# A change to a kernel

A Trainium2 kernel in raw Bass. Each change is traced through the code before it is run; then its result is given, and at the end why.

## The inputs

The reference program's inputs, by name, type and shape:

~~~text
x: float32 [8, 256, 160]
ctx_2048: float32 [8, 512, 256]
L0_xattn_Wq: float32 [160, 160]
L0_xattn_Wk: float32 [160, 256]
L0_xattn_Wv: float32 [160, 256]
L0_xattn_Wk_ip: float32 [160, 256]
L0_xattn_Wv_ip: float32 [160, 256]
L0_xattn_Wo: float32 [160, 160]
L0_xattn_bo: float32 [160]
L1_xattn_a1_wq: float32 [160, 1280]
L1_xattn_a1_wk: float32 [160, 1280]
L1_xattn_a1_wv: float32 [160, 1280]
L1_xattn_a1_wo: float32 [1280, 160]
L1_xattn_a1_bo: float32 [160]
L1_xattn_a2_wq: float32 [160, 1280]
L1_xattn_a2_wk: float32 [256, 1280]
L1_xattn_a2_wv: float32 [256, 1280]
L1_xattn_a2_wo: float32 [1280, 160]
L1_xattn_a2_bo: float32 [160]
L1_xattn_ff_w1: float32 [160, 1280]
L1_xattn_ff_b1: float32 [1280]
L1_xattn_ff_w2: float32 [640, 160]
L1_xattn_ff_b2: float32 [160]
L1_xattn_ln1_g: float32 [160]
L1_xattn_ln1_b: float32 [160]
L1_xattn_ln2_g: float32 [160]
L1_xattn_ln2_b: float32 [160]
L1_xattn_ln3_g: float32 [160]
L1_xattn_ln3_b: float32 [160]
~~~

## The kernel

This version passes the check below. Parts that the changes do not touch are left out, as marked.

~~~python
import numpy as np
import concourse.bass as bass
from concourse import mybir
from contextlib import ExitStack
FP32 = mybir.dt.float32
FP32R = mybir.dt.float32r
BF16 = mybir.dt.bfloat16
ALU = mybir.AluOpType
ACT = mybir.ActivationFunctionType
AX = mybir.AxisListType
B, SQ, C = 8, 256, 160
SK, CC = 512, 256
TEXT = 77
HEADS = 20
D0 = C // HEADS
D1 = 64
INNER = HEADS * D1
FF = 4 * C
P = 128
QT = SQ // P
REST = C - P
# ... lines 22 to 27 stand in the diff
CTX_TERMS = [(0, 0, P), (1, 1, P), (2, 0, P), (3, 1, P), (0, 2, P), (1, 3, P)]
def wait(eng, sem, value):
    if isinstance(value, int) and value <= 0:
        return
    eng.wait_ge(sem, value)
def over_batches(eng, body):
    body(0)
    with eng.Fori(1, B - 1) as b:
        body(b)
# ... lines 37 to 60 stand in the diff
class LayerNorm:
    def __init__(self, nc, ctx, tag, xs, ident, n_terms, gains, bias_rows, psum):
        sb = lambda name, shape, dt: ctx.enter_context(nc.sbuf_tensor(f"{tag}_{name}", shape, dt))
        sem = lambda name: ctx.enter_context(nc.semaphore(f"{tag}_{name}"))
        self.nc, self.xs, self.ident, self.nt, self.gains, self.rows, self.psum = (
            nc, xs, ident, n_terms, gains, bias_rows, psum)
        self.stats = sb("stats", [P, QT, 6], FP32)
        self.mv = sb("mv", [P, QT, 2], FP32)
        self.var = sb("var", [P, QT], FP32)
        self.aggregated = sb("aggregated", [P, 1], FP32)
# ... lines 71 to 77 stand in the diff
        self.rstd_ready = sem("rstd_ready")
        self.xhat_ready = sem("xhat_ready")
        self.biased = sem("biased")
        self.t_ready = sem("t_ready")
        self.n32_ready = sem("n32_ready")
        self.n_hi = sem("n_hi")
        self.n_ready = sem("n_ready")
    def pool_setup(self, pool):
        self.nc.gpsimd.memset(self.half[:], -0.5).then_inc(self.half_set, 1)
        pool.wait_ge(self.half_set, 1)
    def dve_stats(self, dve, m):
        nc = self.nc
        for qt in range(QT):
            last = nc.vector.bn_stats(self.stats[:, qt], self.xs[:, m, qt])
# ... lines 92 to 98 left out
        nc.vector.tensor_scalar(self.var[:], self.mv[:, :, 1], EPS, None, ALU.add).then_inc(self.var_ready, 1)
    def pool_rstd(self, pool, m):
        pool.wait_ge(self.var_ready, m + 1)
        self.nc.gpsimd.tensor_tensor(self.rstd[:], self.var[:], self.half[:], ALU.pow).then_inc(self.rstd_ready, 1)
    def dve_xhat(self, dve, m):
        nc = self.nc
        dve.wait_ge(self.rstd_ready, m + 1)
        for qt in range(QT):
            scalars = (self.mv[:, qt, 0:1], self.rstd[:, qt:qt + 1])
            nc.vector.tensor_scalar(self.xhat[:, qt, 0:C], self.xs[:, m, qt], *scalars, ALU.subtract, ALU.mult)
            for r in range(1, 3):
                last = nc.vector.tensor_scalar(self.xhat[:, qt, P + r * REST:P + (r + 1) * REST],
                                               self.xs[:, m, qt, P:C], *scalars, ALU.subtract, ALU.mult)
        last.then_inc(self.xhat_ready, 1)
        dve.wait_ge(self.xhat_ready, m + 1)
        nc.vector.tensor_tensor(self.xs[:, m], self.xs[:, m], self.rows, ALU.add).then_inc(self.biased, 1)
    def pe_transpose(self, pe, m):
        nc = self.nc
        pe.wait_ge(self.xhat_ready, m + 1)
        for qt in range(QT):
            nc.tensor.transpose(self.psum[:, qt * P:(qt + 1) * P], self.xhat[:, qt, 0:P], self.ident)
        for qt in range(QT):
            last = nc.tensor.transpose(self.psum[0:EXT, SQ + qt * P:SQ + (qt + 1) * P],
                                       self.xhat[:, qt, P:P + EXT], self.ident)
        last.then_inc(self.t_ready, 1)
    def dve_n32(self, dve, m):
# ... lines 125 to 146 stand in the diff
    KB = KT // 2
    NB = 2 * KB
    NS = 2 * QT if cross else 2
    KSLOTS = 4 if cross else 3
    K_TERMS = CTX_TERMS if cross else N_TERMS
    SCALE = float(D1) ** -0.5
    total = PAIRS * B
    with ExitStack() as ctx:
        sb = lambda name, shape, dt: ctx.enter_context(nc.sbuf_tensor(f"{tag}_{name}", shape, dt))
        ps = lambda name, shape: ctx.enter_context(nc.psum_tensor(f"{tag}_{name}", shape, FP32))
        sem = lambda name: ctx.enter_context(nc.semaphore(f"{tag}_{name}"))
        wq = sb("wq", [P, 3, INNER], FP32R)
        wk = sb("wk", [P, KSLOTS, INNER], FP32R)
        wv = sb("wv", [P, KSLOTS, INNER], FP32R)
        wo = sb("wo", [P, PAIRS, C], FP32)
        gains = sb("gains", [P, 4], FP32)
        bo_rows = sb("bo_rows", [P, QT, C], FP32)
        ones = sb("ones", [P, D1], FP32)
        nt = sb("nt", [P, 3, SQ], FP32R)
        q1 = sb("q1", [P, BUFS, 2, SQ], FP32R)
        k1 = sb("k1", [P, BUFS, 2, NK], FP32R)
        q2 = sb("q2", [P, BUFS, 2, SQ], FP32R)
# ... lines 169 to 192 stand in the diff
        v_ready, v_copied = sem("v_ready"), sem("v_copied")
        score_ready, max_done = sem("score_ready"), sem("max_done")
        max_turned, max_placed, rows_set = sem("max_turned"), sem("max_placed"), sem("rows_set")
# ... lines 196 to 199 left out
        ln = LayerNorm(nc, ctx, f"{tag}_ln", xs, ident, nt, gains, bo_rows[:], py)
        pieces = n_weight_pieces(dram["wq"], dram["wq_ext"], wq)
        if cross:
            for w, src in ((wk, dram["wk"]), (wv, dram["wv"])):
                for half in range(2):
                    pieces.append((src[half], P, w[:, half, :], w[:, 2 + half, :], (0, P)))
# ... lines 206 to 212 stand in the diff
            for t in range(PAIRS, PAIRS + 5):
                body(B - 1, t)
        def has_output(b, t):
            return t in (HALF + 3, PAIRS + 3) or (t == 3 and runs(b, t, PAIRS))
        def outputs(b, t):
            return 2 * b + {3: 0, HALF + 3: 1, PAIRS + 3: 2}[t]
        v_banks = [(pb, k_split, 2), (pa, q_split, 1)] if cross else [(pa, q_split, 1)]
        own = [slice(h * D1, (h + 1) * D1) for h in range(2)]
        other = [slice((1 - h) * D1, (2 - h) * D1) for h in range(2)]
        extra = [slice((1 - h) * D1, (1 - h) * D1 + 2) for h in range(2)]
        block = ctx.enter_context(nc.Block())
        @block.sync
# ... lines 225 to 234 stand in the diff
                    sp.dma_start(ct32[:], ctx_t[b]).then_inc(ctx_in, 16)
        @block.tensor
        def _(pe):
            mm = nc.tensor.matmul
            def score(b, t, i):
# ... lines 240 to 246 left out
                if cross:
# ... lines 248 to 266 left out
            def queries(b, t):
                g = PAIRS * b + t
                if t == 0 and cross:
                    pe.wait_ge(ln.n_ready, b + 1)
                if t % 2 == 1:
                    pe.wait_ge(v_copied, KB * (HALF * b + t // 2 + 1))
# ... lines 273 to 278 left out
            def keys(b, t, part):
                g = PAIRS * b + t
                if part == 0:
                    if t == 0:
                        pe.wait_ge(c_ready if cross else ln.n_ready, b + 1)
                    wait(pe, k_split, 2 * g)
                    if cross and t % 2 == 1:
                        pe.wait_ge(v_copied, KB * (HALF * b + t // 2) + 1)
                half = len(K_TERMS) // 2
                for i in range(part * half, (part + 1) * half):
                    ws, xs_, rows = K_TERMS[i]
# ... lines 290 to 328 left out
            def step(b, t):
# ... lines 330 to 345 left out
                if runs(b, t, 1):
# ... lines 347 to 349 left out
                    if runs(b, t, 0) and t == 7 and not is_last(b):
                        pe.wait_ge(ln.n32_ready, b + 2)
                    for qt in range(QT):
                        last = nc.tensor.transpose(py[0:2, qt * P:(qt + 1) * P], negmax[:, (t - 1) % 2, qt, :], ident)
                    last.then_inc(max_turned, 1)
                if runs(b, t, 0) and t == 6 and not is_last(b):
                    pe.wait_ge(max_placed, g)
# ... lines 357 to 367 stand in the diff
        def _(act):
            def hi_ctx(m):
                act.wait_ge(ctx_in, 16 * (m + 1))
                nc.scalar.activation(ct[:, 0:2], ct32[:], ACT.Copy).then_inc(c_hi, 1)
            def exp(b, t, n):
# ... lines 373 to 376 left out
                nc.scalar.activation(probs[:, par, h, 2 * kb:2 * kb + 2, :],
                                     pst[:, n % 2, :].rearrange("p (k q) -> p k q", k=2),
                                     ACT.Exp, scale=SCALE).then_inc(exp_done, 1)
            def step(b, t):
                g, buf = PAIRS * b + t, t % BUFS
                for n in range(NB):
                    if runs(b, t, 2):
                        exp(b, t, n)
                    if runs(b, t, 0) and n == NB // 2 - 1:
                        act.wait_ge(k_ready, g + 1)
                        for h in range(2):
                            nc.scalar.activation(k2[own[h], buf, h, :], pb[own[h], 0:NK], ACT.Copy).then_inc(k_hi, 1)
                        for h in range(2):
                            act.wait_ge(k_hi, 2 * g + h + 1)
                            nc.scalar.activation(k1[own[h], buf, h, :], k2[own[h], buf, h, :].bitcast(FP32),
                                                 ACT.Copy).then_inc(k_copied, 1)
                        if t == PAIRS - 1 and cross and not is_last(b):
                            hi_ctx(b + 1)
                if runs(b, t, 0):
                    act.wait_ge(q_ready, g + 1)
                    for h in range(2):
                        nc.scalar.activation(q1[own[h], buf, h, :], pa[own[h], 0:SQ], ACT.Copy).then_inc(q_hi, 1)
                    for h in range(2):
                        act.wait_ge(q_hi, 2 * g + h + 1)
                        nc.scalar.activation(q1[other[h], buf, h, :], q1[own[h], buf, h, :].bitcast(FP32),
                                             ACT.Copy).then_inc(q_copied, 1)
                if runs(b, t, 1):
                    act.wait_ge(max_turned, g)
                    for h in range(2):
                        last = nc.scalar.activation(q2[extra[h], (t - 1) % BUFS, h, :], py[0:2, 0:SQ], ACT.Copy)
                    last.then_inc(max_placed, 1)
                if runs(b, t, 0):
                    if t % 2 == 0:
                        for kb in range(KB):
                            act.wait_ge(v_ready, KB * (HALF * b + t // 2) + kb + 1)
                            nc.scalar.activation(v[:, 2 * kb:2 * kb + 2, t * P:t * P + 256],
                                                 v_banks[kb][0][:].rearrange("p (k c) -> p k c", k=2),
# ... lines 414 to 429 stand in the diff
        def _(dve):
            def lo_ctx(m):
                dve.wait_ge(c_hi, m + 1)
                nc.vector.tensor_tensor(ct[:, 2:4], ct32[:], ct[:, 0:2].bitcast(FP32),
                                        ALU.subtract).then_inc(c_ready, 1)
            def key_low(b, t, h):
                if runs(b, t, 0):
                    dve.wait_ge(k_hi, 2 * (PAIRS * b + t) + h + 1)
                    nc.vector.tensor_tensor(k1[other[h], t % BUFS, h, :], pb[own[h], 0:NK],
                                            k2[own[h], t % BUFS, h, :].bitcast(FP32), ALU.subtract).then_inc(k_split, 1)
            def step(b, t):
                g, buf = PAIRS * b + t, t % BUFS
                if runs(b, t, 4):
                    g4, slot = g - 4, (t - 4) % HALF
                    if slot == 0 and (t == HALF + 4 or runs(b, t, PAIRS)):
# ... lines 445 to 449 left out
                    nc.vector.tensor_tensor(ot[:, slot, :], pv[:, 0:SQ], recip[:], ALU.mult).then_inc(ot_ready, 1)
                if runs(b, t, 1):
                    g1, par = g - 1, (t - 1) % 2
                    for i in range(NS):
                        dve.wait_ge(score_ready, NS * g1 + i + 1)
                        if cross:
                            h, qt = i // QT, i % QT
                            out, src = negmax[:, par, qt, h:h + 1], pscore[:, i % 2, :]
                        else:
                            out, src = negmax[:, par, :, i], pscore[:, i % 2, :].rearrange("p (q k) -> p q k", q=QT)
                        nc.vector.tensor_reduce(out, src, AX.X, ALU.max, negate=True).then_inc(max_done, 1)
# ... lines 461 to 470 left out
                if runs(b, t, 0):
                    for h in range(2):
                        dve.wait_ge(q_hi, 2 * g + h + 1)
                        last = nc.vector.tensor_tensor(q2[own[h], buf, h, :], pa[own[h], 0:SQ],
                                                       q1[own[h], buf, h, :].bitcast(FP32), ALU.subtract)
                    last.then_inc(q_split, 1)
                if has_output(b, t):
                    m = b if t == HALF + 3 else (B - 1 if t >= PAIRS else b - 1)
                    dve.wait_ge(y_ready, outputs(b, t))
                    dve.wait_ge(ln.biased, m + 1)
                    nc.vector.tensor_tensor(xs[:, m], xs[:, m], py[:, 0:QT * C].rearrange("p (q c) -> p q c", q=QT),
                                            ALU.add).then_inc(y_taken, 1)
                if runs(b, t, 0) and not is_last(b):
                    if t == 2:
                        ln.dve_stats(dve, b + 1)
                    if t == 4:
                        ln.dve_xhat(dve, b + 1)
                    if t == 6:
                        ln.dve_n32(dve, b + 1)
# ... lines 490 to 503 stand in the diff
        def _(pool):
            def key_sums(b, t, h):
# ... lines 506 to 509 left out
                src = probs[:, par, h]
                if cross:
                    wait(pool, sum_ready, 2 * g2 + h)
                    nc.gpsimd.tensor_tensor(half_sum[:, h], src[:, 0:2], src[:, 2:4], ALU.add).then_inc(half_done, 1)
                    wait(pool, half_done, 2 * g2 + h + 1)
                    src = half_sum[:, h]
                nc.gpsimd.tensor_tensor(key_sum[:, par, h], src[:, 0], src[:, 1], ALU.add).then_inc(sum_ready, 1)
            def step(b, t):
                for h in range(2):
                    if runs(b, t, 2):
# ... lines 520 to 535 stand in the diff
    STEPS = 2 * GROUPS
    TURNS = B // 2
    SCALE = float(D0) ** -0.5
    total = GROUPS * B
    WIDE = GROUPS * P
    with ExitStack() as ctx:
        sb = lambda name, shape, dt: ctx.enter_context(nc.sbuf_tensor(f"{tag}_{name}", shape, dt))
        ps = lambda name, shape: ctx.enter_context(nc.psum_tensor(f"{tag}_{name}", shape, FP32))
        sem = lambda name: ctx.enter_context(nc.semaphore(f"{tag}_{name}"))
        wq = sb("wq", [P, 3, WIDE], FP32R)
        wk = sb("wk", [P, 4, WIDE], FP32R)
        wk_ip = sb("wk_ip", [P, 4, WIDE], FP32R)
# ... lines 548 to 554 stand in the diff
        is_text, is_ip = marks[:, 8:9], marks[:, 9:10]
        text_row, ip_row = marks[:, 10:11], marks[:, 11:12]
        pick = sb("pick", [P, P], FP32)
        x32 = sb("x32", [P, 2, SQ], FP32)
        nt = sb("nt", [P, 3, SQ], FP32R)
# ... lines 560 to 564 left out
        qm = sb("qm", [P, GROUPS, GROUP, SQ], FP32R)
        k4 = sb("k4", [P, GROUPS, SK], FP32R)
        v = sb("v", [P, 2, KT, HEADS, ROWS], FP32)
        negmax = sb("negmax", [P, 2, QT, GROUP, ROWS], FP32)
        probs = sb("probs", [P, 2, GROUP, KT, SQ], FP32)
        sums = sb("sums", [P, 2, SQ], FP32)
        recip = sb("recip", [P, SQ], FP32)
        ot = sb("ot", [P, GROUPS, SQ], FP32)
# ... lines 573 to 580 stand in the diff
        q4_done, qm_ready, k4_ready = sem("q4_done"), sem("qm_ready"), sem("k4_ready")
        v_ready, v_copied = sem("v_ready"), sem("v_copied")
        score_ready, max_done = sem("score_ready"), sem("max_done")
# ... lines 584 to 586 left out
        recip_done, ot_ready = sem("recip_done"), sem("ot_ready")
        biased, y_ready, y_taken = sem("biased"), sem("y_ready"), sem("y_taken")
        pieces = n_weight_pieces(dram["wq"], dram["wq_ext"], wq)
# ... lines 590 to 596 stand in the diff
            for t in range(STEPS):
                step(0, t)
            with eng.Fori(1, TURNS - 1) as a:
# ... lines 600 to 603 left out
        def new_batch(a, t):
            if t % GROUPS != GROUPS - 1 or (isinstance(a, int) and STEPS * a + t >= total - 1):
                return None
            return 2 * a + t // GROUPS + 1
# ... lines 608 to 618 stand in the diff
                sp.dma_start(ct32[:], ctx_t[b]).then_inc(ctx_in, 16)
        @block.tensor
        def _(pe):
            mm = nc.tensor.matmul
            def score(a, t, i):
                g1, buf, j, qt = STEPS * a + t - 1, (t - 1) % GROUPS, i // QT, i % QT
# ... lines 625 to 631 left out
            def turned_scores(a, t, n):
                g2, buf, j, kb = STEPS * a + t - 2, (t - 2) % GROUPS, n // (KT // 2), n % (KT // 2)
# ... lines 634 to 641 left out
            def project(out, w, rows_cols, acts, terms, which):
                for i in which:
                    ws, xs_, rows = terms[i]
                    last = mm(out, w[0:rows, ws, rows_cols], acts(xs_, rows), start=i == 0, stop=i == len(terms) - 1)
                return last
            def projections(a, t, n):
                g, u = STEPS * a + t, t % GROUPS
                b, cols = 2 * a + t // GROUPS, slice(u * P, (u + 1) * P)
                if n == 0:
                    if u == 0:
                        pe.wait_ge(in_ready, b + 1)
                    if u == 3:
                        pe.wait_ge(v_copied, KT * (b + 1))
# ... lines 655 to 669 left out
            def weighted_sums(a, t, kt):
                g3, par, u3 = STEPS * a + t - 3, (t - 3) % 2, (t - 3) % GROUPS
                vb = (t - 3) // GROUPS % 2
                if kt == 0:
                    if u3 == 0:
                        wait(pe, v_copied, KT * ((2 * a + t // GROUPS if t < STEPS else B - 1) + 1))
# ... lines 676 to 682 left out
            def step(a, t):
# ... lines 684 to 686 left out
                for n in range(NB):
# ... lines 688 to 702 left out
                    if n == 5 and runs(a, t, 4):
                        g4, par = g - 4, t % 2
                        if (t - 4) % GROUPS == 0:
                            wait(pe, y_taken, 2 * a + (t - 4) // GROUPS)
# ... lines 707 to 710 left out
                if runs(a, t, 1):
# ... lines 712 to 714 left out
                    for qt in range(QT):
                        last = nc.tensor.transpose(pb[:, qt * P:(qt + 1) * P],
                                                   negmax[:, (t - 1) % 2, qt].rearrange("p j r -> p (j r)"), ident)
                    last.then_inc(max_turned, 1)
                if runs(a, t, 0) and u == 2:
                    b = 2 * a + t // GROUPS
                    pe.wait_ge(q4_done, g + 1)
                    for kt in range(KT):
                        if kt == 1:
                            pe.wait_ge(max_placed, GROUP * g)
                        if kt >= 2:
                            pe.wait_ge(v_copied, KT * b + kt - 1)
                        for i, (ws, xs_, rows) in enumerate(CTX_TERMS):
                            last = mm((pa, pb)[kt % 2][:, 0:2 * C], ct[0:rows, xs_, kt * P:(kt + 1) * P],
                                      wv[0:rows, ws, :], start=i == 0, stop=i == len(CTX_TERMS) - 1)
# ... lines 730 to 736 stand in the diff
            def hi_inputs(m, part):
                if part == 0:
                    act.wait_ge(x_in, 16 * (m + 1))
                    nc.scalar.activation(nt[:, 0], x32[:, 0], ACT.Copy)
                    nc.scalar.activation(nt[0:EXT, 2], x32[0:EXT, 1], ACT.Copy).then_inc(in_hi, 1)
                    return
                act.wait_ge(ctx_in, 16 * (m + 1))
                nc.scalar.activation(ct[:, part - 1], ct32[:, part - 1], ACT.Copy).then_inc(in_hi, 1)
            def exp(a, t, n):
                g2, par, j, kb = STEPS * a + t - 2, t % 2, n // (KT // 2), n % (KT // 2)
# ... lines 747 to 749 left out
                nc.scalar.activation(probs[:, par, j, 2 * kb:2 * kb + 2, :],
# ... lines 751 to 757 left out
            def step(a, t):
# ... lines 759 to 778 left out
                if runs(a, t, 1):
                    act.wait_ge(max_turned, g)
                    for j in range(GROUP):
                        rows = slice(j * ROWS, j * ROWS + 2)
                        nc.scalar.activation(qm[rows, (t - 1) % GROUPS, j, :], pb[rows, 0:SQ],
                                             ACT.Copy).then_inc(max_placed, 1)
                if runs(a, t, 3):
# ... lines 786 to 788 left out
                    nc.scalar.activation(sums[:, par, :], pv[:, 0:SQ], ACT.Copy).then_inc(sums_copied, 1)
                if runs(a, t, 0) and u == 2:
                    b, vb = 2 * a + t // GROUPS, t // GROUPS
                    for kt in range(KT):
                        act.wait_ge(v_ready, KT * b + kt + 1)
                        src = (pa, pb)[kt % 2]
                        heads = lambda i: src[:, i * C:(i + 1) * C].rearrange("p (h d) -> p h d", d=D0)
                        ip = v[:, vb, kt, :, D0:2 * D0]
                        if kt == 0:
                            nc.scalar.activation(v[:, vb, 0, :, 0:D0], heads(0), ACT.Copy, scale=is_text)
                            last = nc.scalar.activation(ip, heads(1), ACT.Copy, scale=is_ip)
                        else:
                            last = nc.scalar.activation(ip, heads(1), ACT.Copy)
                        last.then_inc(v_copied, 1)
            act.wait_ge(small_in, 64)
# ... lines 804 to 810 stand in the diff
            def lo_inputs(m, part):
                dve.wait_ge(in_hi, 3 * m + part + 1)
                minus = lambda out, x, hi: nc.vector.tensor_tensor(out, x, hi.bitcast(FP32), ALU.subtract)
                if part == 0:
                    minus(nt[:, 1], x32[:, 0], nt[:, 0])
                    minus(nt[2 * REST:EXT, 2], x32[2 * REST:EXT, 1], nt[2 * REST:EXT, 2])
                else:
                    last = minus(ct[:, 1 + part], ct32[:, part - 1], ct[:, part - 1])
                    if part == 2:
                        last.then_inc(in_ready, 1)
            def maximum(a, t, i):
                g1, par, j, qt = STEPS * a + t - 1, (t - 1) % 2, i // QT, i % QT
                dve.wait_ge(score_ready, NS * g1 + i + 1)
                for s, keys in enumerate((slice(0, TEXT), slice(TEXT, SK))):
# ... lines 825 to 827 left out
            def step(a, t):
# ... lines 829 to 831 left out
                for i in range(NS):
                    if runs(a, t, 1):
                        maximum(a, t, i)
                    if i == 2 and runs(a, t, 0):
# ... lines 836 to 838 left out
                        fuse(out=k4[:, buf, 0:TEXT], in0=pa[:, SQ:SQ + TEXT], scalar=k_lo,
                             in1=k_signed[:, 0:TEXT].bitcast(FP32), op0=ALU.mult, op1=ALU.add).then_inc(q4_done, 1)
                    if i == 3 and runs(a, t, 5) and (t - 5) % GROUPS == GROUPS - 1:
                        m = 2 * a + (t - 5) // GROUPS
                        nc.vector.tensor_tensor(xs[:, m], xs[:, m], bo_rows[:], ALU.add).then_inc(biased, 1)
                        dve.wait_ge(biased, m + 1)
                        dve.wait_ge(y_ready, m + 1)
                        nc.vector.tensor_tensor(xs[:, m], xs[:, m],
                                                pd[:, 0:QT * C].rearrange("p (q c) -> p q c", q=QT),
                                                ALU.add).then_inc(y_taken, 1)
                    if i == 4 and runs(a, t, 0):
                        dve.wait_ge(b_rounded, g + 1)
                        fuse(out=k4[:, buf, TEXT:SK], in0=pb[:, TEXT:SK], scalar=k_lo,
                             in1=k_signed[:, TEXT:SK].bitcast(FP32), op0=ALU.mult, op1=ALU.add).then_inc(k4_ready, 1)
                    if i >= 5 and new_batch(a, t) is not None:
                        lo_inputs(new_batch(a, t), i - 5)
                if runs(a, t, 4):
                    g4, par, u4 = g - 4, t % 2, (t - 4) % GROUPS
# ... lines 857 to 860 left out
                    nc.vector.tensor_tensor(ot[:, u4, :], sums[:, par, :], recip[:], ALU.mult).then_inc(ot_ready, 1)
            dve.wait_ge(small_in, 64)
            dve.wait_ge(v_cleared, 1)
            for vb in range(2):
                nc.vector.memset(v[:, vb, 1:KT, :, 3 * D0:4 * D0], 1.0)
                for s in range(2):
                    cols = slice((2 + s) * D0, (3 + s) * D0)
                    last = nc.vector.tensor_scalar(v[:, vb, 0, :, cols], v[:, vb, 0, :, cols],
                                                   marks[:, 8 + s:9 + s], None, ALU.add)
# ... lines 870 to 883 stand in the diff
        ps = lambda name, shape: ctx.enter_context(nc.psum_tensor(f"{tag}_{name}", shape, FP32))
        sem = lambda name: ctx.enter_context(nc.semaphore(f"{tag}_{name}"))
        w1 = sb("w1", [P, 3, 2 * FF], FP32R)
        w2 = sb("w2", [P, FT, C], FP32)
# ... lines 888 to 912 stand in the diff
            sp.wait_ge(stored, 16 * B)
        @block.tensor
        def _(pe):
            mm = nc.tensor.matmul
            def batch(b):
                pe.wait_ge(ln.n_ready, b + 1)
                for i in range(FT):
                    wait(pe, hidden_ready, FT * (b - 1) + i + 1)
                    for s in range(2):
                        cols = slice((s * FT + i) * P, (s * FT + i + 1) * P)
                        for k, (ws, xs_, rows) in enumerate(N_TERMS):
                            last = mm(ph[:, i, s * SQ:(s + 1) * SQ], w1[0:rows, ws, cols], nt[0:rows, xs_, :],
                                      start=k == 0, stop=k == len(N_TERMS) - 1)
                    last.then_inc(h_ready, 1)
                if not is_last(b):
                    ln.pe_transpose(pe, b + 1)
# ... lines 929 to 932 left out
                        last = mm(py[:, qt * C:(qt + 1) * C], hidden[:, i, qt * P:(qt + 1) * P], w2[:, i, :],
                                  start=i == 0, stop=i == FT - 1)
# ... lines 935 to 941 stand in the diff
            def batch(b):
                for i in range(FT):
                    act.wait_ge(h_ready, FT * b + i + 1)
                    nc.scalar.activation(gate[:, i, :], ph[:, i, SQ:2 * SQ], ACT.Gelu,
# ... lines 946 to 952 stand in the diff
        @block.vector
        def _(dve):
            def batch(b):
                if not is_last(b):
                    ln.dve_stats(dve, b + 1)
                    ln.dve_xhat(dve, b + 1)
                for i in range(FT):
                    dve.wait_ge(gelu_done, FT * b + i + 1)
                    nc.vector.scalar_tensor_tensor(out=hidden[:, i, :], in0=ph[:, i, 0:SQ], scalar=b1[:, i:i + 1],
                                                   in1=gate[:, i, :], op0=ALU.add,
                                                   op1=ALU.mult).then_inc(hidden_ready, 1)
                if not is_last(b):
                    ln.dve_n32(dve, b + 1)
                    ln.dve_lo(dve, b + 1)
                dve.wait_ge(y_ready, b + 1)
                dve.wait_ge(ln.biased, b + 1)
                nc.vector.tensor_tensor(xs[:, b], xs[:, b], py[:, 0:QT * C].rearrange("p (q c) -> p q c", q=QT),
                                        ALU.add).then_inc(y_taken, 1)
            dve.wait_ge(small_in, 64)
# ... lines 972 to 978 stand in the diff
        def _(pool):
            ln.pool_setup(pool)
            ln.pool_rstd(pool, 0)
            with pool.Fori(1, B) as b:
                ln.pool_rstd(pool, b)
def build(nc, t, out):
# ... lines 985 to 990 stand in the diff
            def _(sp):
                sp.dma_start(ident[:], t["ident"]).then_inc(inputs_in, 16)
# ... lines 993 to 1002 stand in the diff
    main = lambda w: w[:P]
    ext = lambda w: np.concatenate([w[P:]] * 3)
    rows = lambda bias: np.broadcast_to(bias, (P, QT, C))
    by_tile = lambda w: w.reshape(-1, P, w.shape[-1]).transpose(1, 0, 2)
    arrays = {"ident": np.eye(P, dtype=np.float32),
              "x": x.reshape(B, QT, P, C).transpose(0, 2, 1, 3),
              "ctx_t": ctx.transpose(0, 2, 1).reshape(B, 2, P, SK).transpose(0, 2, 1, 3)}
    x_t = x.transpose(0, 2, 1)
    both = np.zeros((B, P, 2, SQ), np.float32)
    both[:, :, 0] = x_t[:, :P]
    both[:, :EXT, 1] = np.concatenate([x_t[:, P:]] * 3, axis=1)
    arrays["x_t"] = both
    repeat = lambda w: np.broadcast_to(w.reshape(-1, HEADS, 1, D0), (w.shape[0], HEADS, 4, D0)).reshape(w.shape[0], -1)
    w0 = {k: inputs[f"L0_xattn_{k}"].T for k in ("Wq", "Wk", "Wv", "Wk_ip", "Wv_ip", "Wo")}
    wq = repeat(w0["Wq"])
# ... lines 1018 to 1029 left out
    wo = np.zeros((GROUPS, GROUP, 4, D0, C), np.float32)
# ... lines 1031 to 1036 left out
    def gains(n):
        g, b = inputs[f"L1_xattn_{n}_g"], inputs[f"L1_xattn_{n}_b"]
        out = np.zeros((P, 4), np.float32)
        out[:, 0], out[:, 1] = g[:P], b[:P]
        out[:EXT, 2], out[:EXT, 3] = np.concatenate([g[P:]] * 3), np.concatenate([b[P:]] * 3)
        return out
    for a, n in (("a1", "ln1"), ("a2", "ln2")):
        w = {k: inputs[f"L1_xattn_{a}_{k}"] for k in ("wq", "wk", "wv", "wo", "bo")}
        layers[a] = {"wq": main(w["wq"]), "wq_ext": ext(w["wq"]), "wo": by_tile(w["wo"]),
                     "bo_rows": rows(w["bo"]), "gains": gains(n)}
# ... lines 1047 to 1051 left out
    w1 = inputs["L1_xattn_ff_w1"]
    layers["ff"] = {"w1": main(w1), "w1_ext": ext(w1), "w2": by_tile(inputs["L1_xattn_ff_w2"]),
                    "b1": inputs["L1_xattn_ff_b1"].reshape(-1, P).T, "b2_rows": rows(inputs["L1_xattn_ff_b2"]),
                    "gains": gains("ln3")}
# ... lines 1056 to 1078 left out
~~~

## The check

Each version is built for the chip and then run in the instruction-level simulator with its race detector on. The run must end, and the outputs must be finite and agree with the reference within bounds. A version can fail by a data race, a semaphore race, a deadlock, NaN or inf, wrong values, a read of memory that it has not written, or a refusal by the build. The simulator fills memory that was never written with NaN and refuses most reads of bytes that still belong to an earlier tile.

## Change 1, to the kernel above

~~~diff
--- before.py
+++ after.py
@@ -22,6 +22,7 @@
 EXT = 3 * REST
 PAIRS = HEADS // 2
 HALF = PAIRS // 2
+DVE_PIECES, POOL_PIECES = (1, 2, 3, 5), (0, 4)
 BUFS = 5
 EPS = 1e-5
 N_TERMS = [(0, 0, P), (1, 0, P), (0, 1, P), (2, 2, EXT)]
@@ -37,24 +38,42 @@
     body(B - 1)
 def is_last(b):
     return isinstance(b, int) and b == B - 1
-def split_weights(nc, sems, staging, pieces):
-    loaded, rounded, done = sems
-    def load(sp):
-        for k, (src, rows, _, _, _) in enumerate(pieces):
-            wait(sp, done, k - 1)
-            sp.dma_start(staging[0:rows, k % 2, 0:src.shape[1]], src).then_inc(loaded[k % 2], 16)
-    def high(act):
+class Weights:
+    def __init__(self, nc, ctx, tag, raw, width, n_pieces, one_by_one):
+        sem = lambda name: ctx.enter_context(nc.semaphore(f"{tag}_{name}"))
+        self.nc, self.raw, self.width = nc, raw, width
+        self.one_by_one, self.n_pieces = one_by_one, n_pieces
+        self.loaded = [sem(f"loaded{k}") for k in range(n_pieces if one_by_one else 1)]
+        self.rounded = sem("rounded")
+        self.done = sem("w_done")
+    def place(self, k, rows, cols):
+        r0, r1 = rows
+        return self.raw[r0:r1, k * self.width:k * self.width + cols]
+    def load(self, sp, sources):
+        for k, (src, rows) in enumerate(sources):
+            arrived = self.loaded[k if self.one_by_one else 0]
+            sp.dma_start(self.place(k, (0, rows), src.shape[1]), src).then_inc(arrived, 16)
+    def high(self, act, pieces):
         for k, (src, rows, hi, _, _) in enumerate(pieces):
-            act.wait_ge(loaded[k % 2], 16 * (k // 2 + 1))
-            nc.scalar.activation(hi, staging[0:rows, k % 2, 0:src.shape[1]], ACT.Copy).then_inc(rounded, 1)
-    def low(dve):
-        for k, (src, rows, hi, lo, lo_rows) in enumerate(pieces):
-            r0, r1 = lo_rows
-            dve.wait_ge(rounded, k + 1)
+            if self.one_by_one:
+                act.wait_ge(self.loaded[k], 16)
+            elif k == 0:
+                act.wait_ge(self.loaded[0], 16 * self.n_pieces)
+            self.nc.scalar.activation(hi, self.place(k, (0, rows), src.shape[1]), ACT.Copy).then_inc(self.rounded, 1)
+    def low(self, eng, tensor_tensor, pieces, which):
+        for k in which:
+            src, rows, hi, lo, lo_rows = pieces[k]
+            eng.wait_ge(self.rounded, k + 1)
             minus = lo if lo_rows != (0, rows) else hi
-            nc.vector.tensor_tensor(lo, staging[r0:r1, k % 2, 0:src.shape[1]], minus.bitcast(FP32),
-                                    ALU.subtract).then_inc(done, 1)
-    return load, high, low
+            tensor_tensor(lo, self.place(k, lo_rows, src.shape[1]), minus.bitcast(FP32),
+                          ALU.subtract).then_inc(self.done, 1)
+def weight_sources(dram, ext_of, halves_of):
+    out = []
+    for name in ext_of:
+        out += [(dram[name], P), (dram[name + "_ext"], EXT)]
+    for name in halves_of:
+        out += [(dram[name][half], P) for half in range(2)]
+    return out
 def n_weight_pieces(src_main, src_ext, slots):
     return [(src_main, P, slots[:, 0, :], slots[:, 1, :], (0, P)),
             (src_ext, EXT, slots[0:EXT, 2, :], slots[REST:2 * REST, 2, :], (REST, 2 * REST))]
@@ -71,7 +90,7 @@
         self.rstd = sb("rstd", [P, QT], FP32)
         self.half = sb("half", [P, QT], FP32)
         self.xhat = sb("xhat", [P, QT, P + EXT], FP32)
-        self.n32 = sb("n32", [P, 2, SQ], FP32)
+        self.n32 = [sb("n32", [P, SQ], FP32), sb("n32_ext", [EXT, SQ], FP32)]
         self.half_set = sem("half_set")
         self.stats_chain = sem("stats_chain")
         self.var_ready = sem("var_ready")
@@ -125,22 +144,22 @@
         nc = self.nc
         dve.wait_ge(self.t_ready, m + 1)
         g, gains = self.gains, nc.vector.tensor_scalar
-        gains(self.n32[:, 0], self.psum[:, 0:SQ], g[:, 0:1], g[:, 1:2], ALU.mult, ALU.add)
-        gains(self.n32[0:EXT, 1], self.psum[0:EXT, SQ:2 * SQ], g[0:EXT, 2:3], g[0:EXT, 3:4],
+        gains(self.n32[0][:], self.psum[:, 0:SQ], g[:, 0:1], g[:, 1:2], ALU.mult, ALU.add)
+        gains(self.n32[1][:], self.psum[0:EXT, SQ:2 * SQ], g[0:EXT, 2:3], g[0:EXT, 3:4],
               ALU.mult, ALU.add).then_inc(self.n32_ready, 1)
     def act_hi(self, act, m):
         nc = self.nc
         act.wait_ge(self.n32_ready, m + 1)
-        nc.scalar.activation(self.nt[:, 0], self.n32[:, 0], ACT.Copy)
-        nc.scalar.activation(self.nt[0:EXT, 2], self.n32[0:EXT, 1], ACT.Copy).then_inc(self.n_hi, 1)
+        nc.scalar.activation(self.nt[:, 0], self.n32[0][:], ACT.Copy)
+        nc.scalar.activation(self.nt[0:EXT, 2], self.n32[1][:], ACT.Copy).then_inc(self.n_hi, 1)
     def dve_lo(self, dve, m):
         nc = self.nc
         dve.wait_ge(self.n_hi, m + 1)
-        nc.vector.tensor_tensor(self.nt[:, 1], self.n32[:, 0], self.nt[:, 0].bitcast(FP32), ALU.subtract)
+        nc.vector.tensor_tensor(self.nt[:, 1], self.n32[0][:], self.nt[:, 0].bitcast(FP32), ALU.subtract)
         lo = self.nt[2 * REST:EXT, 2]
-        nc.vector.tensor_tensor(lo, self.n32[2 * REST:EXT, 1], lo.bitcast(FP32),
+        nc.vector.tensor_tensor(lo, self.n32[1][2 * REST:EXT], lo.bitcast(FP32),
                                 ALU.subtract).then_inc(self.n_ready, 1)
-def attention_layer(nc, tag, xs, ident, dram, ctx_t):
+def attention_layer(nc, tag, xs, ident, dram, ctx_t, raw, weights, load_next):
     cross = ctx_t is not None
     NK = SK if cross else SQ
     KT = NK // P
@@ -169,24 +188,26 @@
         k2 = sb("k2", [P, BUFS, 2, NK], FP32R)
         v = sb("v", [P, KT, INNER], FP32)
         negmax = sb("negmax", [P, 2, QT, 2], FP32)
-        probs = sb("probs", [P, 2, 2, KT, SQ], FP32)
-        key_sum = sb("key_sum", [P, 2, 2, SQ], FP32)
         recip = sb("recip", [P, SQ], FP32)
-        ot = sb("ot", [P, HALF, SQ], FP32)
         if cross:
-            half_sum = sb("half_sum", [P, 2, 2, SQ], FP32)
-            staging = probs[:].rearrange("p b h k q -> p (b h k q)")[:, 0:2 * INNER].rearrange("p (s n) -> p s n", s=2)
+            cut = lambda start, size: raw[:, start:start + size]
+            n_probs, n_ot, n_sum = 4 * KT * SQ, HALF * SQ, 4 * SQ
+            probs = cut(0, n_probs).rearrange("p (b h k q) -> p b h k q", b=2, h=2, k=KT)
+            ot = cut(n_probs, n_ot).rearrange("p (s q) -> p s q", s=HALF)
+            key_sum = cut(n_probs + n_ot, n_sum).rearrange("p (b h q) -> p b h q", b=2, h=2)
+            half_sum = cut(n_probs + n_ot + n_sum, n_sum).rearrange("p (h k q) -> p h k q", h=2, k=2)
         else:
-            staging = sb("staging", [P, 2, INNER], FP32)[:]
+            probs = sb("probs", [P, 2, 2, KT, SQ], FP32)[:]
+            key_sum = sb("key_sum", [P, 2, 2, SQ], FP32)[:]
+            ot = sb("ot", [P, HALF, SQ], FP32)[:]
         if cross:
             ct32 = sb("ct32", [P, 2, NK], FP32)
             ct = sb("ct", [P, 4, NK], FP32R)
         pa, pb, pv, py = (ps(name, [P, 512]) for name in ("pa", "pb", "pv", "py"))
         pscore = ps("pscore", [P, 2, 512])
         pst = ps("pst", [P, 2, 512])
-        loaded = [sem("loaded0"), sem("loaded1")]
-        rounded, w_done, small_in = sem("rounded"), sem("w_done"), sem("small_in")
-        zeroed, ones_set = sem("zeroed"), sem("ones_set")
+        small_in, wo_in = sem("small_in"), sem("wo_in")
+        q2_zeroed, k2_zeroed, ones_set = sem("q2_zeroed"), sem("k2_zeroed"), sem("ones_set")
         ctx_in, c_hi, c_ready = sem("ctx_in"), sem("c_hi"), sem("c_ready")
         q_ready, q_hi, q_copied, q_split = (sem(f"q_{s}") for s in ("ready", "hi", "copied", "split"))
         k_ready, k_hi, k_copied, k_split = (sem(f"k_{s}") for s in ("ready", "hi", "copied", "split"))
@@ -206,7 +227,6 @@
         else:
             pieces += n_weight_pieces(dram["wk"], dram["wk_ext"], wk)
             pieces += n_weight_pieces(dram["wv"], dram["wv_ext"], wv)
-        load_w, high_w, low_w = split_weights(nc, (loaded, rounded, w_done), staging, pieces)
         def runs(b, t, lag):
             return not isinstance(b, int) or 0 <= PAIRS * b + t - lag < total
         def tail(body):
@@ -225,10 +245,12 @@
         def _(sp):
             sp.dma_start(gains[:], dram["gains"]).then_inc(small_in, 16)
             sp.dma_start(bo_rows[:], dram["bo_rows"]).then_inc(small_in, 16)
-            sp.dma_start(wo[:], dram["wo"]).then_inc(small_in, 16)
             if cross:
                 sp.dma_start(ct32[:], ctx_t[0]).then_inc(ctx_in, 16)
-            load_w(sp)
+            sp.dma_start(wo[:], dram["wo"]).then_inc(wo_in, 16)
+            if load_next:
+                sp.wait_ge(weights.done, len(pieces))
+                load_next(sp)
             if cross:
                 with sp.Fori(1, B) as b:
                     sp.wait_ge(c_ready, b)
@@ -357,11 +379,12 @@
                     ln.pe_transpose(pe, b + 1)
                 if runs(b, t, 0) and t % 2 == 0:
                     values(b, t)
+            ln.pe_transpose(pe, 0)
+            pe.wait_ge(weights.done, len(pieces))
             pe.wait_ge(ones_set, 1)
             pe.wait_ge(rows_set, 1)
-            pe.wait_ge(small_in, 48)
-            ln.pe_transpose(pe, 0)
-            pe.wait_ge(w_done, len(pieces))
+            pe.wait_ge(q2_zeroed, 1)
+            pe.wait_ge(wo_in, 16)
             over_batches(pe, lambda b: [step(b, t) for t in range(PAIRS)])
             tail(step)
         @block.scalar
@@ -414,16 +437,16 @@
                                                  ACT.Copy).then_inc(v_copied, 1)
                     if t == PAIRS - 1 and not is_last(b):
                         ln.act_hi(act, b + 1)
-            act.wait_ge(zeroed, 1)
+            weights.high(act, pieces)
+            ln.act_hi(act, 0)
+            if cross:
+                hi_ctx(0)
+            act.wait_ge(k2_zeroed, 1)
             for buf in range(BUFS):
                 for h in range(2):
                     last = nc.scalar.activation(k2[extra[h], buf, h, :], ident[0:2, h:h + 1].broadcast_to([2, NK]),
                                                 ACT.Copy)
             last.then_inc(rows_set, 1)
-            high_w(act)
-            ln.act_hi(act, 0)
-            if cross:
-                hi_ctx(0)
             over_batches(act, lambda b: [step(b, t) for t in range(PAIRS)])
             tail(step)
         @block.vector
@@ -490,14 +513,15 @@
                     if t == PAIRS - 1:
                         ln.dve_lo(dve, b + 1)
             nc.vector.memset(ones[:], 1.0).then_inc(ones_set, 1)
-            dve.wait_ge(small_in, 48)
             ln.dve_stats(dve, 0)
+            dve.wait_ge(small_in, 32)
             ln.dve_xhat(dve, 0)
             ln.dve_n32(dve, 0)
-            low_w(dve)
+            weights.low(dve, nc.vector.tensor_tensor, pieces, DVE_PIECES)
             ln.dve_lo(dve, 0)
             if cross:
                 lo_ctx(0)
+            nc.vector.memset(k2[:].bitcast(FP32), 0.0).then_inc(k2_zeroed, 1)
             over_batches(dve, lambda b: [step(b, t) for t in range(PAIRS)])
             tail(step)
         @block.gpsimd
@@ -520,16 +544,17 @@
                         key_sums(b, t, h)
                 if runs(b, t, 0) and t == 3 and not is_last(b):
                     ln.pool_rstd(pool, b + 1)
-            nc.gpsimd.memset(q2[:].bitcast(FP32), 0.0)
-            nc.gpsimd.memset(k2[:].bitcast(FP32), 0.0).then_inc(zeroed, 1)
             ln.pool_setup(pool)
             ln.pool_rstd(pool, 0)
+            pool.wait_ge(ln.rstd_ready, 1)
+            weights.low(pool, nc.gpsimd.tensor_tensor, pieces, POOL_PIECES)
+            nc.gpsimd.memset(q2[:].bitcast(FP32), 0.0).then_inc(q2_zeroed, 1)
             over_batches(pool, lambda b: [step(b, t) for t in range(PAIRS)])
             tail(step)
 GROUP = 4
 GROUPS = HEADS // GROUP
 ROWS = P // GROUP
-def narrow_attention_layer(nc, tag, xs, ident, dram, x_t, ctx_t):
+def narrow_attention_layer(nc, tag, xs, ident, dram, x_t, ctx_t, weights, load_next):
     KT = SK // P
     NB = GROUP * KT // 2
     NS = GROUP * QT
@@ -548,7 +573,6 @@
         wv = sb("wv", [P, 4, 2 * C], FP32R)
         wo = sb("wo", [P, GROUPS, C], FP32)
         bo_rows = sb("bo_rows", [P, QT, C], FP32)
-        staging = sb("staging", [P, 2, WIDE], FP32)
         marks = sb("marks", [P, 12], FP32)
         q_lo, q_sign, k_lo, k_sign = (marks[:, i:i + 1] for i in range(4))
         head_mask = [marks[:, 4 + j:5 + j] for j in range(GROUP)]
@@ -573,8 +597,7 @@
         pa, pb, pv, pd = ps("pa", [P, 512]), ps("pb", [P, 512]), ps("pv", [P, 512]), ps("pd", [P, 512])
         pscore = ps("pscore", [P, 2, 512])
         pst = ps("pst", [P, 2, 512])
-        loaded = [sem("loaded0"), sem("loaded1")]
-        rounded, w_done, small_in = sem("rounded"), sem("w_done"), sem("small_in")
+        small_in = sem("small_in")
         v_cleared, v_marked, consts_set = sem("v_cleared"), sem("v_marked"), sem("consts_set")
         x_in, ctx_in, in_hi, in_ready = sem("x_in"), sem("ctx_in"), sem("in_hi"), sem("in_ready")
         q_ready, k_ready, a_rounded, b_rounded = sem("q_ready"), sem("k_ready"), sem("a_rounded"), sem("b_rounded")
@@ -590,7 +613,6 @@
         for w, src in ((wk, dram["wk"]), (wk_ip, dram["wk_ip"]), (wv, dram["wv"])):
             for half in range(2):
                 pieces.append((src[half], P, w[:, half, :], w[:, 2 + half, :], (0, P)))
-        load_w, high_w, low_w = split_weights(nc, (loaded, rounded, w_done), staging, pieces)
         def runs(a, t, lag):
             return not isinstance(a, int) or 0 <= STEPS * a + t - lag < total
         def turns(eng, step, lags):
@@ -608,11 +630,13 @@
         block = ctx.enter_context(nc.Block())
         @block.sync
         def _(sp):
+            weights.load(sp, weight_sources(dram, ["wq"], ["wk", "wk_ip", "wv"]))
             for place, name in ((marks, "marks"), (pick, "pick"), (wo, "wo"), (bo_rows, "bo_rows")):
                 sp.dma_start(place[:], dram[name]).then_inc(small_in, 16)
             sp.dma_start(x32[:], x_t[0]).then_inc(x_in, 16)
             sp.dma_start(ct32[:], ctx_t[0]).then_inc(ctx_in, 16)
-            load_w(sp)
+            sp.wait_ge(weights.done, len(pieces))
+            load_next(sp)
             with sp.Fori(1, B) as b:
                 sp.wait_ge(in_ready, b)
                 sp.dma_start(x32[:], x_t[b]).then_inc(x_in, 16)
@@ -730,7 +754,7 @@
                         last.then_inc(v_ready, 1)
             pe.wait_ge(consts_set, 1)
             pe.wait_ge(small_in, 64)
-            pe.wait_ge(w_done, len(pieces))
+            pe.wait_ge(weights.done, len(pieces))
             turns(pe, step, 6)
         @block.scalar
         def _(act):
@@ -804,7 +828,7 @@
             act.wait_ge(v_marked, 1)
             for part in range(3):
                 hi_inputs(0, part)
-            high_w(act)
+            weights.high(act, pieces)
             turns(act, step, 6)
         @block.vector
         def _(dve):
@@ -870,14 +894,14 @@
             last.then_inc(v_marked, 1)
             for part in range(3):
                 lo_inputs(0, part)
-            low_w(dve)
+            weights.low(dve, nc.vector.tensor_tensor, pieces, range(len(pieces)))
             dve.wait_ge(consts_set, 1)
             turns(dve, step, 6)
         @block.gpsimd
         def _(pool):
             nc.gpsimd.memset(v[:], 0.0).then_inc(v_cleared, 1)
             nc.gpsimd.memset(negmax[:], 0.0).then_inc(consts_set, 1)
-def feed_forward_layer(nc, tag, xs, ident, dram, out):
+def feed_forward_layer(nc, tag, xs, ident, dram, out, raw):
     FT = FF // P
     with ExitStack() as ctx:
         sb = lambda name, shape, dt: ctx.enter_context(nc.sbuf_tensor(f"{tag}_{name}", shape, dt))
@@ -888,25 +912,23 @@
         b1 = sb("b1", [P, 2 * FT], FP32)
         b2_rows = sb("b2_rows", [P, QT, C], FP32)
         gains = sb("gains", [P, 4], FP32)
-        staging = sb("staging", [P, 2, 2 * FF], FP32)
         nt = sb("nt", [P, 3, SQ], FP32R)
         gate = sb("gate", [P, FT, SQ], FP32)
         hidden = sb("hidden", [P, FT, SQ], FP32)
         ph = ps("ph", [P, FT, 512])
         pt, py = ps("pt", [P, 512]), ps("py", [P, 512])
-        loaded = [sem("loaded0"), sem("loaded1")]
-        rounded, w_done, small_in = sem("rounded"), sem("w_done"), sem("small_in")
+        small_in = sem("small_in")
         h_ready, gelu_done, hidden_ready = sem("h_ready"), sem("gelu_done"), sem("hidden_ready")
         y_ready, y_taken, stored = sem("y_ready"), sem("y_taken"), sem("stored")
         ln = LayerNorm(nc, ctx, f"{tag}_ln", xs, ident, nt, gains, b2_rows[:], pt)
+        weights = Weights(nc, ctx, tag, raw, 2 * FF, 2, True)
         pieces = n_weight_pieces(dram["w1"], dram["w1_ext"], w1)
-        load_w, high_w, low_w = split_weights(nc, (loaded, rounded, w_done), staging, pieces)
         block = ctx.enter_context(nc.Block())
         @block.sync
         def _(sp):
+            weights.load(sp, weight_sources(dram, ["w1"], []))
             for place, name in ((gains, "gains"), (b2_rows, "b2_rows"), (b1, "b1"), (w2, "w2")):
                 sp.dma_start(place[:], dram[name]).then_inc(small_in, 16)
-            load_w(sp)
             with sp.Fori(0, B) as b:
                 sp.wait_ge(y_taken, b + 1)
                 sp.dma_start(out[b], xs[:, b]).then_inc(stored, 16)
@@ -935,7 +957,7 @@
                 last.then_inc(y_ready, 1)
             pe.wait_ge(small_in, 64)
             ln.pe_transpose(pe, 0)
-            pe.wait_ge(w_done, len(pieces))
+            pe.wait_ge(weights.done, len(pieces))
             over_batches(pe, batch)
         @block.scalar
         def _(act):
@@ -946,7 +968,7 @@
                                          bias=b1[:, FT + i:FT + i + 1]).then_inc(gelu_done, 1)
                 if not is_last(b):
                     ln.act_hi(act, b + 1)
-            high_w(act)
+            weights.high(act, pieces)
             act.wait_ge(small_in, 64)
             ln.act_hi(act, 0)
             over_batches(act, batch)
@@ -972,7 +994,7 @@
             ln.dve_stats(dve, 0)
             ln.dve_xhat(dve, 0)
             ln.dve_n32(dve, 0)
-            low_w(dve)
+            weights.low(dve, nc.vector.tensor_tensor, pieces, range(len(pieces)))
             ln.dve_lo(dve, 0)
             over_batches(dve, batch)
         @block.gpsimd
@@ -985,6 +1007,10 @@
     with ExitStack() as ctx:
         xs = ctx.enter_context(nc.sbuf_tensor("xs", [P, B, QT, C], FP32))
         ident = ctx.enter_context(nc.sbuf_tensor("identity", [P, P], FP32))
+        raw = ctx.enter_context(nc.sbuf_tensor("raw_weights", [P, 6 * INNER], FP32))
+        weights = {"l0": Weights(nc, ctx, "l0", raw, GROUPS * P, 8, True),
+                   "a1": Weights(nc, ctx, "a1", raw, INNER, 6, False),
+                   "a2": Weights(nc, ctx, "a2", raw, INNER, 6, False)}
         inputs_in = ctx.enter_context(nc.semaphore("inputs_in"))
         with nc.Block() as block:
             @block.sync
@@ -993,10 +1019,12 @@
                 with sp.Fori(0, B) as b:
                     sp.dma_start(xs[:, b], t["x"][b]).then_inc(inputs_in, 16)
                 sp.wait_ge(inputs_in, 16 * (B + 1))
-        narrow_attention_layer(nc, "l0", xs, ident[:], t["l0"], t["x_t"], t["ctx_t"])
-        attention_layer(nc, "a1", xs, ident[:], t["a1"], None)
-        attention_layer(nc, "a2", xs, ident[:], t["a2"], t["ctx_t"])
-        feed_forward_layer(nc, "ff", xs, ident[:], t["ff"], out)
+        load_a1 = lambda sp: weights["a1"].load(sp, weight_sources(t["a1"], ["wq", "wk", "wv"], []))
+        load_a2 = lambda sp: weights["a2"].load(sp, weight_sources(t["a2"], ["wq"], ["wk", "wv"]))
+        narrow_attention_layer(nc, "l0", xs, ident[:], t["l0"], t["x_t"], t["ctx_t"], weights["l0"], load_a1)
+        attention_layer(nc, "a1", xs, ident[:], t["a1"], None, raw, weights["a1"], load_a2)
+        attention_layer(nc, "a2", xs, ident[:], t["a2"], t["ctx_t"], raw, weights["a2"], None)
+        feed_forward_layer(nc, "ff", xs, ident[:], t["ff"], out, raw)
 def laid_out(inputs):
     x, ctx = inputs["x"], inputs["ctx_2048"]
     halves = lambda w: w.reshape(2, P, w.shape[-1])
~~~

### Trace

1. Hunks in the diff's order.
- Constants: `DVE_PIECES`, `POOL_PIECES` split six weight pieces over two engines.
- `split_weights` becomes class `Weights`: a region of `raw`, semaphores `loaded*`, `rounded`, `w_done`; `weight_sources` lists the DMA sources.
- `LayerNorm.n32` becomes two tensors, `[P, SQ]` and `[EXT, SQ]`.
- `attention_layer`: for cross, `probs`, `ot`, `key_sum`, `half_sum` are cut from `raw`; `zeroed` splits into `q2_zeroed`, `k2_zeroed`; `wo` gets `wo_in`.
- sync, tensor, scalar, vector, gpsimd preambles reordered; the k2 memset moves to DVE, and part of the low split moves to Pool.
- Narrow layer and feed forward: `staging` removed, `weights` used; the narrow layer prefetches a1's weights.
- `build`: `raw` `[P, 6 * INNER]`, three `Weights`, `load_a1`, `load_a2`.

2. Bounds of `raw`: INNER = 20*64 = 1280, so it has 7680 floats. l0: width 640, 8 pieces, ends at 5120 (wv pieces use 320 columns of their 640). a1 and a2: 6*1280 = 7680, exact. ff: width 2*640 = 1280, 2 pieces, 2560. In a2 the cuts are 4*4*256 = 4096, then 5*256 = 1280, then 1024 and 1024, ending at 7424. All are inside. The rearranges multiply out: 2*2*4*256, 5*256, 2*2*256, 2*2*256.

3. Do the source order and the piece order agree? l0 sources: wq, wq_ext, then halves of wk, wk_ip, wv; pieces append the same loop. a1: main and ext of wq, wk, wv; the pieces match. a2: wq, wq_ext, wk halves, wv halves; the pieces match, six in all. `(1, 2, 3, 5)` with `(0, 4)` covers 0 to 5 once each. Pieces 0 and 4 are full-row pieces in both layers, so Pool never takes an ext piece. For an ext piece, `place(k, (32, 64), ...)` lines up by partition with `slots[32:64, 2]`, which `high` filled first.

4. DMA counts. With `one_by_one`, each l0 piece has its own semaphore and ACT waits 16. For a1 and a2 one semaphore takes six DMAs and ACT waits 96 only at k == 0. The Trainium skill (DMA page) warns that an intermediate value on a shared semaphore tells nothing about which bytes landed; 96 is the full total, so every byte has landed. No intermediate wait exists.

5. Is `raw` overwritten while still read? l0's sync: `sp.wait_ge(weights.done, len(pieces))` is 8, then `load_next(sp)`. Each done increment is a low subtract that waited `rounded`, so both ACT's and DVE's reads of all eight pieces are complete. In a1 the wait is 6, from 4 DVE and 2 Pool increments; the total can only be reached when all are in, so two producers on `done` create no ambiguous wait. a1's own probs are private tensors, so a2's prefetch into `raw` meets nothing there.

6. In a2 does the first write to `probs` overtake weight reads? `exp` follows the scores from PE, and PE executes `pe.wait_ge(weights.done, len(pieces))` before `over_batches`. Thus ACT's first write at lag 2 follows Pool's and DVE's last reads. `half_sum`, `key_sum` and `ot` come after exp or after PE sums. In ff, `weights.load` writes `raw` after a2's block has closed, the same boundary that separates the reused SBUF of successive layers. The prefetch crossing a block end is covered by `loaded`, which lives in `build`'s scope, not the layer's.

7. Preamble deadlock check for an attention layer.
DVE: ones, stats, small_in 32, xhat (waits rstd 1 from Pool), n32 (t_ready from PE), low, `dve_lo` (n_hi), `lo_ctx` (c_hi), k2 memset.
Pool: half, rstd (var_ready), low, q2 memset.
PE: transposes first, needing only xhat and ident; then done, ones_set, rows_set, q2_zeroed, wo_in.
ACT: high (loaded), act_hi (n32_ready), hi_ctx (ctx_in), k2_zeroed, rows.
DVE never waits on rows_set, and ACT's n_hi and c_hi precede its wait on k2_zeroed. No cycle. l0: the sync wait for 8 needs x32 and ct32, both issued before it.

8. Was something protected by the dropped `small_in` 48? gains and bo_rows are two DMAs, total 32, awaited by DVE before `dve_xhat` adds `rows` and `dve_n32` reads `gains`. `dve_stats` now runs earlier but reads only xs, loaded in `build`'s block or written by prior layers. wo is read by PE after `wo_in` 16. Closed.

9. Zeroing. q2: DVE's own rows follow q_hi, thus PE's projection, thus `q2_zeroed`; ACT's extra rows follow max_turned from PE. k2: extra rows follow `k2_zeroed` on ACT itself, and own rows come later on the same queue. `rows_set` reaches PE. Every consumer is behind one of these semaphores.

10. py between the batch-0 transposes and the steps: PE's first step comes after done = 6, which includes DVE pieces issued after `dve_n32`, and `dve_lo` needs n_hi. VectorE is in order and its n32_ready gated ACT. No later write to py precedes the n32 read.

11. Pool operands: `nc.gpsimd.tensor_tensor` reads raw and the bitcast hi slot and writes the lo slot, all SBUF; no PSUM touched. Pool reads `hi` written by ACT after `rounded >= k + 1`. `pool.wait_ge(ln.rstd_ready, 1)` separates it from the preceding Pool instruction. Pool's later q2 memset touches other bytes. Output dtype FP32R is what the matmul slot declares, the same subtraction as on DVE; the Trainium skill does not say anything against it for GPSIMD.

12. n32 split: `n32[1][64:96]` and `nt[64:96, 2]` start in the same quadrant, and `[0:EXT]` PSUM rows match 96 rows. Both ACT reads are behind n32_ready on the second write.

13. Space in a2, bytes per partition: xs 10240, ident 512, raw 30720 = 41472. Layer: wq 15360, wk 20480, wv 20480, wo 6400, gains 16, bo 1280, ones 256, nt 3072, q1 10240, k1 20480, q2 10240, k2 20480, v 20480, negmax 32, recip 1024, ct32 4096, ct 8192 = 162608. LayerNorm: about 92 + 1792 + 2048 = 3932. Total 208012. The SBUF page gives about 208 KiB; about 4,800 remain. The before version carried 29696 for probs, ot, key_sum and half_sum instead of raw, so growth is 1024. Small-tensor padding costs at most a few hundred bytes. It fits. a1 and ff are far smaller, and l0 loses 5120 of staging and stays near 196 KB by the printed tensors. Semaphores gained are about a dozen by the printed names.

14. Weighing. No fault was reached. The riskiest new access is a2's `probs` written into `raw`, where the weights were; `pe.wait_ge(weights.done, len(pieces))` closes it, and the prefetch write is closed by the sync engine's wait on the same count. What remains is the tight a2 space and FP32R output on Pool. The forecast is a pass.

Verdict before the run: it passes the check (chance of passing: 87 in 100).

### Result

The version passed the check.

## Why change 1 passed

A near version failed with a data race:

~~~text
RaceCondition: Serialization hazard (Pool instruction with Q7 core 2 reading SBUF partitions 32-47 then Pool instruction with Q7 core 0 reading SBUF partitions 32-47): the earlier instruction is Pool instruction #9 and engine Pool is only synchronized with Pool instructions through #7 when the current instruction issues; two Q7 cores both reading, or both writing, the same 16 SBUF partitions at the same time can corrupt data and hang the Pool engine (seen on trn2 hardware). Make the Pool engine wait for the earlier instruction's completion before it issues the current one.
Earlier instruction:
[cut]
~~~

From that version to this one (the hunks that bear on the fault; 8 others are left out):

~~~diff
--- before.py
+++ after.py
@@ -23,5 +23,5 @@
 PAIRS = HEADS // 2
 HALF = PAIRS // 2
-DVE_PIECES, POOL_PIECES = (0, 2, 3, 5), (1, 4)
+DVE_PIECES, POOL_PIECES = (1, 2, 3, 5), (0, 4)
 BUFS = 5
 EPS = 1e-5
@@ -542,4 +547,5 @@
             ln.pool_setup(pool)
             ln.pool_rstd(pool, 0)
+            pool.wait_ge(ln.rstd_ready, 1)
             weights.low(pool, nc.gpsimd.tensor_tensor, pieces, POOL_PIECES)
             nc.gpsimd.memset(q2[:].bitcast(FP32), 0.0).then_inc(q2_zeroed, 1)
~~~

The easiest place to break was Pool's new share of the low split. `weights.low` waits only on `rounded`, an ACT counter, so nothing holds one Pool piece behind the one before it.

In the near version `POOL_PIECES = (1, 4)`. Piece 1 is an ext piece with `lo_rows` `(REST, 2 * REST)`, partitions 32 to 64. Q7 cores are counted from the operand's start, so core 0 reads 32-47 there, while in an operand starting at 0 core 2 reads them. The message names exactly that pair, core 2 then core 0. The earlier instruction is likely the `ALU.pow` of `pool_rstd`. The message supplies the rule.

`DVE_PIECES, POOL_PIECES = (1, 2, 3, 5), (0, 4)` keeps this version right: pieces 0 and 4 have `lo_rows` `(0, P)`, like the neighbouring `pow` and `memset`, so each core keeps its partitions. `pool.wait_ge(ln.rstd_ready, 1)` also orders the `pow` before piece 0. Alone, with `(1, 4)`, it would leave piece 1 beside piece 4 unordered (not run).

On a chip. No chip run of this version is shown, and a pass in the simulator leaves that open.

The trace in hindsight. The forecast was right. Step 3 holds the deciding fact, "Pool never takes an ext piece", but uses it only for alignment. Step 11 credits the `rstd_ready` wait and does not ask what separates piece 0 from piece 4; their equal start partition does.

Step 13 is false in "stays near 196 KB by the printed tensors": the printed l0 tensors with `xs`, `ident` and `raw` sum to 179120 bytes; the declarations of `ct32`, `ct`, `q_signed`, `k_signed` and `q4` are left out. The a2 sum, 208012, recounts; the four lines left out of that layer's declarations, 196 to 199, stand after its tensors, among its semaphores. The pass settles the a2 space doubt and the FP32R output on Pool.

To carry over. When work moves to Pool, compare the start partitions of each Pool instruction's operands with those of every earlier Pool instruction not yet known complete: if two operands, both read or both written, start on different partitions and their ranges overlap, a wait that follows the earlier one's completion or an explicit drain is needed, and a wait on a counter that does not itself follow that completion, such as `rounded`, does not supply it.
